# A change to a kernel

A Trainium2 kernel in raw Bass. Each change is traced through the code before it is run; then its result is given, and at the end why.

## The inputs

The reference program's inputs, by name, type and shape:

~~~text
x: float32 [16, 128, 256]
ctx_2048: float32 [16, 128, 256]
L0_attn_wq: float32 [256, 256]
L0_attn_wk: float32 [256, 256]
L0_attn_wv: float32 [256, 256]
L0_attn_wo: float32 [256, 256]
L0_attn_bern_u: float32 [1, 16]
L0_ffn_router_w: float32 [32, 256]
L0_ffn_e_bias: float32 [32]
L0_ffn_W_gate: float32 [32, 256, 128]
L0_ffn_W_up: float32 [32, 256, 128]
L0_ffn_W_down: float32 [32, 128, 256]
L0_ffn_shared_gate: float32 [256, 256]
L0_ffn_shared_up: float32 [256, 256]
L0_ffn_shared_down: float32 [256, 256]
L1_attn_W_key: float32 [64, 256]
L1_attn_W_value: float32 [64, 256]
L1_attn_W_output: float32 [256, 64]
L1_attn_W_shift: float32 [256, 256]
L1_attn_gate: float32 [256]
L1_attn_time_decay: float32 [64]
L1_attn_time_first: float32 [64]
L1_attn_ln_gamma: float32 [256]
L1_attn_ln_beta: float32 [256]
L1_ffn_router_w: float32 [256, 8]
L1_ffn_gate_up_w: float32 [8, 256, 256]
L1_ffn_down_w: float32 [8, 128, 256]
L1_ffn_shared_gate_w: float32 [256, 128]
L1_ffn_shared_up_w: float32 [256, 128]
L1_ffn_shared_down_w: float32 [128, 256]
~~~

## The kernel

This version passes the check below. Parts that the changes do not touch are left out, as marked.

~~~python
from contextlib import ExitStack
import concourse.bass as bass
from concourse import mybir
F32 = mybir.dt.float32
I32 = mybir.dt.int32
U32 = mybir.dt.uint32
ALU = mybir.AluOpType
ACT = mybir.ActivationFunctionType
AX = mybir.AxisListType
NB, T, D = 16, 128, 256
KT = D // 128
EPS = 1e-5
# ... lines 13 to 20 left out
CONST_AT, CONST_COLS = {}, 0
# ... lines 22 to 68 left out
EX1, TOP1, I1 = 8, 2, 128
EXS = EX1 + 1
REGION1 = NB * T + T
TILES1 = NB * TOP1 + EX1 - 1
ROWS1 = EX1 * REGION1 + (EX1 - 1) * T
ROW1 = D + 1
def await_count(eng, sem, count):
    if isinstance(count, int) and count <= 0:
        return
    eng.wait_ge(sem, count)
# ... lines 79 to 86 left out
        self.sem, self.base, self.n = sem, 0, 0
    def did(self, ins):
        ins.then_inc(self.sem, 1)
        self.n += 1
# ... lines 91 to 94 left out
def pipeline(eng, step, head, unroll, last_phase, count=None, per_step=0, total=NB,
             past=0, per_turn=None, begun=0, between=None):
# ... lines 97 to 114 left out
        count.base, count.n = base + turns * n0, 0
# ... lines 116 to 119 left out
def decoder_kernel(nc, A, out):
    with ExitStack() as ctx:
        def keep(name, shape, dt=F32):
            return ctx.enter_context(nc.sbuf_tensor(name, shape, dt))
        def sem(name):
            return ctx.enter_context(nc.semaphore(name))
        bank = ctx.enter_context(nc.psum_tensor("bank", [128, 8, 512], F32))
# ... lines 127 to 130 left out
        rstd = keep("rstd", [128, NB])
# ... lines 132 to 134 left out
        def table(name, rows=128):
            at, width = CONST_AT[name]
            return const[0:rows, at:at + width]
# ... lines 138 to 144 left out
        dve_chain, act_chain = Count(sem("dve_done")), Count(sem("act_done"))
# ... lines 146 to 157 left out
        c_e = keep("c_e", [128, 2, 2, 4, 2 * D])
# ... lines 159 to 161 left out
        c_sq = c_q1[:, 0].rearrange("p o m -> p (o m)")
# ... lines 163 to 169 stand in the diff
            "sT_in_psum", "e_ready", "vT_ready", "pv_done", "inv_ready", "att_ready", "h_ready", "sqc_ready",
# ... lines 171 to 173 left out
        def sb(name, shape, dt=F32):
            return scope.enter_context(nc.sbuf_tensor(name, shape, dt))
# ... lines 176 to 182 left out
        ones = table("ones")
# ... lines 184 to 203 left out
        a_vp = sb("a_vp", [NK0, H0, 32])
# ... lines 205 to 234 left out
        wgu = sb("wgu", [128, EXS, KT, 2 * I0])
# ... lines 236 to 244 left out
        RG = 4
# ... lines 246 to 252 left out
        r_top = sb("r_top", [128, RG, 8])
        r_topi = sb("r_topi", [128, RG, 8], U32)
# ... lines 255 to 284 left out
        slots_zero, y_zero, y_used = sem("slots_zero"), sem("y_zero"), sem("y_used")
# ... lines 286 to 320 left out
        (f_loaded, f_pe, f_h_ready, f_hT_in_psum, f_hT_ready, f_shift_in_psum, f_xs_ready, f_var_ready,
         f_rstd_ready, f_z_ready, f_zT_in_psum, f_zT_ready, f_kv_in_psum, f_k_ready, f_wkvx_ready,
         f_state_ready, f_out_in_psum, f_gate_exp, f_setup) = (sem(x) for x in (
             "f_loaded", "f_pe", "f_h_ready", "f_hT_in_psum", "f_hT_ready", "f_shift_in_psum",
             "f_xs_ready", "f_var_ready", "f_rstd_ready", "f_z_ready", "f_zT_in_psum", "f_zT_ready",
# ... lines 326 to 353 stand in the diff
        o_y = both[:, 0:NB * TOP1 * D].rearrange("p (b k d) -> p b k d", b=NB, k=TOP1)
        l_sig = m_sig[:, :, :].rearrange("p a b -> p (a b)")
        l_hid = [r_t[:, :, :, :].rearrange("p a b c -> p (a b c)"), m_wdn[:, :, :].rearrange("p a b -> p (a b)")]
# ... lines 357 to 362 left out
        xp1_dram = nc.dram_tensor("xp1_dram", (ROWS1, ROW1), F32).ap()
# ... lines 364 to 374 left out
        def stats(dve, count, b, ready=None, way=0):
# ... lines 376 to 379 left out
        def stats_part(dve, count, b, part, ready=None, way=0):
# ... lines 381 to 389 left out
        def pool_rstd(pool, b, done, stats_of=None, ready=None):
            await_count(pool, stats_of or stats_ready, done + b + 1)
# ... lines 392 to 476 left out
        def attn_scalar(act):
            nc.scalar.preload_act_table_set("natural_log_exp_and_others")
            count = act_chain
            def step(n, u, uses):
# ... lines 481 to 492 left out
                if live(n, 0):
# ... lines 494 to 496 left out
                    nc.scalar.copy(a_hT[:, p0], src).then_inc(a_hT_ready, 1)
                    nc.scalar.copy(a_hTk[:, p0, :, 0:SINK], src[:, :, 0:SINK]).then_inc(a_hT_ready, 1)
                    nc.scalar.copy(a_hTk[:, p0, :, SINK:NK0], src[:, :, REC0:T]).then_inc(a_hT_ready, 1)
                if live(n, 3):
                    act.wait_ge(a_s_shifted, n - 2)
                    nc.scalar.activation(a_p[:, p1], a_p[:, p1], ACT.Exp,
                                         scale=HD0 ** -0.5).then_inc(a_p_ready, 1)
                if live(n, 1):
                    act.wait_ge(a_qkv_in_psum, n)
                    await_count(act, a_vp_ready, 2 * (n - VBUF))
                    nc.scalar.copy(a_v[:, (u - 1) % VBUF, :], bank[0:NK0, 2, 0:D]).then_inc(a_v_ready, 1)
                if live(n, 5):
# ... lines 509 to 512 left out
                    nc.scalar.activation(a_inv[:, :], a_inv[:, :], ACT.Exp,
                                         scale=-1.0).then_inc(a_inv_ready, 1)
            pipeline(act, step, 8, 4, 5, count, 1)
        def attn_vector(dve):
            count = dve_chain
            def step(n, u, uses):
# ... lines 519 to 525 left out
                if live(n, 0):
                    dve.wait_ge(rstd_ready, n + 1)
                    await_count(dve, a_hT_in_psum, n - 1)
                    nc.vector.tensor_scalar(a_h[:, p0, :], x_sb[:, n, :], moments[:, n, 0:1],
                                            rstd[:, bass.ds(n, 1)], ALU.subtract, ALU.mult).then_inc(a_h_ready, 1)
# ... lines 531 to 553 left out
                if live(n, 3):
# ... lines 555 to 559 left out
                    nc.vector.tensor_tensor(
                        a_p[:, p1].rearrange("p (b h) k -> p b h k", b=4), s_bank,
                        a_max[:, :].rearrange("p (b h) -> p b h", b=4).unsqueeze(3)
                        .to_broadcast([128, 4, 4, NK0]), ALU.subtract).then_inc(a_s_shifted, 1)
# ... lines 564 to 581 left out
                if live(n, 1):
# ... lines 583 to 587 left out
                    half = HD0 // 2
# ... lines 589 to 593 left out
                    count.did(nc.vector.tensor_tensor(
                        a_cos[:, :].rearrange("p (h c) -> p h c", h=heads), raw,
                        rope_cos.unsqueeze(1).to_broadcast([128, heads, HD0]), ALU.mult))
                    count.sync(dve)
                    nc.vector.tensor_tensor(a_qk[:, p1, :], a_cos[:, :], a_rot[:, :],
                                            ALU.add).then_inc(a_qk_ready, 1)
# ... lines 600 to 606 stand in the diff
                        nc.vector.tensor_tensor(
                            a_vp[:, :, :].rearrange("p (j o) c -> p j o c", o=2)[
# ... lines 609 to 655 left out
        def cross0_tensor(pe, done):
# ... lines 657 to 716 left out
            pe.wait_ge(pad_ready, 3)
            for t in range(NB + 3):
# ... lines 719 to 722 left out
                if t >= 3:
                    pe.wait_ge(S["vT_ready"], 2 * (t - 2))
                    pe.wait_ge(S["e_ready"], HX * (t - 3) + 4)
                    if t == 3:
                        pe.wait_ge(x_ready, done)
# ... lines 728 to 741 left out
        def exps(act, b, c, banks, par, scale):
            for j in range(4):
# ... lines 744 to 746 left out
                nc.scalar.activation(c_e[:, b % 2, par, j, :], bank[:, banks[j], :], ACT.Exp,
                                     scale=scale).then_inc(cross["e_ready"], 1)
# ... lines 749 to 752 left out
        def inverse(act):
            act_chain.sync(act)
            nc.scalar.activation(c_inv[:, :], c_inv[:, :], ACT.Exp, scale=-1.0).then_inc(cross["inv_ready"], 1)
        def cross0_scalar(act):
            S = cross
            for t in range(NB + 4):
                if t >= 4:
                    inverse_log(act, t - 4, 0)
                if 1 <= t <= NB:
                    act.wait_ge(S["mT_in_psum"], t)
                    await_count(act, S["q1_ready"], t - 1)
# ... lines 764 to 769 stand in the diff
        def attend(dve, b, c, pv, done):
            dve.wait_ge(cross["inv_ready"], c + 1)
            await_count(dve, x_ready, done + b)
            nc.vector.tensor_tensor(c_att[:, :], bank[:, pv, 0:D], c_inv[:, :],
                                    ALU.mult).then_inc(cross["att_ready"], 1)
        def cross0_vector(dve, done):
            S, count = cross, dve_chain
            def row_max(t, par, j):
                dve.wait_ge(S["s_in_psum"], HX * t + 4 * par + j + 1)
                if par == 0 and j == 0:
                    dve.wait_ge(pad_ready, 3)
                    await_count(dve, S["mT_in_psum"], t - 1)
                at = parity_rows(par, j)
# ... lines 783 to 786 left out
            for t in range(NB + 4):
                b = t - 4
                for par in range(2):
                    for j in range(4):
# ... lines 791 to 794 left out
                        if b >= 0 and par == 1 and j < 3:
                            if j == 0:
                                dve.wait_ge(x_ready, done + b + 1)
# ... lines 798 to 813 left out
        def cross0_prepare(pool, b):
# ... lines 815 to 819 left out
            for par in range(2):
                nc.gpsimd.tensor_scalar(
                    c_k[:, b % 4, par, :], c_ctx[:, b % 2, :], table("parity")[:, par:par + 1],
                    table("one_row")[:, par:par + 1], ALU.mult, ALU.add).then_inc(S["k_ready"], 1)
# ... lines 824 to 836 left out
        def cross0_gpsimd(pool, rdone):
            S = cross
            for t in range(NB + 5):
                if 1 <= t <= NB:
# ... lines 841 to 843 left out
                    nc.gpsimd.tensor_tensor(
                        c_q1[:, (t - 1) % 2].rearrange("p o m -> p (o m)"),
                        c_qm[:, (t - 1) % 2].rearrange("p o m -> p (o m)"), c_mx[:, :],
                        ALU.subtract).then_inc(S["q1_ready"], 1)
# ... lines 848 to 886 left out
        def cross1_tensor(pe, done):
            S = cross
            def scores_T(t, par):
# ... lines 890 to 893 left out
                for half in range(2):
                    for j in range(4):
# ... lines 896 to 906 left out
                        mm = nc.tensor.matmul(
                            bank[:, ring1(t, 5 * par + j), half * D:half * D + D],
                            head_rows(c_kn[:, b % 2, half * 128:half * 128 + 128], j),
                            head_rows(c_qn[:, b % 2, par, :], j), start=True, stop=True,
                            tile_position=(32 * j, 0))
                        if half == 1:
                            mm.then_inc(S["sT_in_psum"], 1)
            pe.wait_ge(f_xs_ready, NB)
            pe.wait_ge(f_wkvx_ready, NB)
# ... lines 916 to 922 stand in the diff
                    scores_T(t, 0)
                if t < NB:
# ... lines 925 to 927 left out
                    nc.tensor.matmul(bank[:, ring1(t, 4), :], table("group_ones"), c_sq[:, :],
                                     start=True, stop=True).then_inc(S["ss_in_psum"], 1)
                if 3 <= t < NB + 3:
                    pe.wait_ge(S["vT_ready"], 2 * (NB + t - 2))
                    pe.wait_ge(S["e_ready"], HX * (NB + t - 3) + 4)
                    if t == 3:
                        pe.wait_ge(x_ready, done)
# ... lines 935 to 963 stand in the diff
                    act.wait_ge(S["ss_ready"], t)
# ... lines 965 to 967 left out
                if 1 <= t <= NB:
                    count.sync(act)
                    nc.scalar.activation(c_ss[:, :], c_ss[:, :], ACT.Exp,
                                         scale=-0.5).then_inc(S["inv_norm"], 1)
# ... lines 972 to 975 left out
                if 7 <= t < NB + 7:
# ... lines 977 to 989 stand in the diff
                    await_count(dve, S["unit_ready"], 3 * (t - 1))
                    nc.vector.tensor_scalar(
                        c_h[:, t % 2, :], x_sb[:, t, :], moments[:, t, 0:1], rstd[:, t:t + 1],
                        ALU.subtract, ALU.mult).then_inc(S["h_ready"], 1)
# ... lines 994 to 997 left out
                if 1 <= t <= NB:
# ... lines 999 to 1003 left out
                    for par in range(2):
                        nc.vector.scalar_tensor_tensor(
                            c_qn[:, p1, par, :], c_h[:, p1, :], table("parity")[:, par:par + 1],
# ... lines 1007 to 1011 left out
                                            ALU.max).then_inc(S["ss_ready"], 1)
# ... lines 1013 to 1037 stand in the diff
                    nc.gpsimd.tensor_copy(rows1[:, :, :, D], table("back_to1").rearrange("p (b k) -> p b k", k=TOP1)
                                          ).then_inc(back_to_ready, 1)
# ... lines 1040 to 1049 left out
                    residual(pool, t - 4, NB + t - 4)
                if 2 <= t < NB + 2:
# ... lines 1052 to 1061 stand in the diff
                    load_context(sp, t, NB + t, (cross["unit_ready"], 3 * (t - 1)))
                if t >= 1:
                    load_contextT(sp, t - 1, NB + t - 1)
        def shared_tensor(pe, done):
            def step(n, u, uses):
# ... lines 1067 to 1094 left out
                if live(n, 2):
                    pe.wait_ge(m_hidT_ready, n - 1)
                    await_count(pe, x_ready, done + n - 2)
# ... lines 1098 to 1105 left out
                    nc.tensor.matmul(rank, table("before"), r_chosen[:, :, :], start=True, stop=False)
# ... lines 1107 to 1116 left out
        def shared_scalar(act, done):
            def step(n, u, uses):
                if live(n, 1):
                    act.wait_ge(m_gu_in_psum, n)
                    await_count(act, m_hid_ready, n - 2)
                    nc.scalar.activation(m_sig[:, (u - 1) % 2, :], bank[:, SGU[(u - 1) % 2], 0:SH0],
                                         ACT.Sigmoid).then_inc(m_sig_ready, 1)
# ... lines 1124 to 1134 left out
                if live(n, 0):
                    act.wait_ge(m_logit_in_psum, n + 1)
                    await_count(act, r_taken, uses(RG, RG))
                    nc.scalar.activation(r_score[:, u % RG, :], bank[:, 1, 0:EX0],
                                         ACT.Sigmoid).then_inc(m_s_ready, 1)
# ... lines 1140 to 1142 left out
        def shared_vector(dve, done):
# ... lines 1144 to 1227 left out
            def step(n, u, uses):
                nonlocal experts
                if live(n, 0):
                    dve.wait_ge(rstd_ready, done + n + 1)
                    nc.vector.tensor_scalar(
                        rows[:, n, 0:D], x_sb[:, n, :], moments[:, n, 0:1],
                        rstd[:, bass.ds(n, 1)], ALU.subtract, ALU.mult).then_inc(m_h_ready, 1)
# ... lines 1235 to 1256 left out
            seq(nc.vector.memset(r_seen[:, :], 0.0))
# ... lines 1258 to 1264 stand in the diff
                    pool.wait_ge(m_slot_ready, b // RG + 1)
                    pool.wait_ge(m_h_ready, b + RG)
                for k in range(TOP0):
                    pool.indirect_dma_start(
                        out=xp_dram, out_offset=bass.IndirectOffsetOnAxis(ap=m_slot[:, b, k:k + 1], axis=0),
# ... lines 1270 to 1303 left out
        def expert_scalar(act):
            def step(n, u, uses):
# ... lines 1306 to 1310 left out
                if live(n, 2, EX0):
                    act.wait_ge(d_hidT_in_psum, n - 1)
                    await_count(act, d_y_in_psum, n - 3)
                    nc.scalar.copy(d_hidT[:, u % 2, :], bank[:, 2, 0:CAP]).then_inc(d_hidT_ready, 1)
                if live(n, 1, EX0):
                    act.wait_ge(d_gu_in_psum, n)
                    await_count(act, d_hid_ready, n - 1)
                    nc.scalar.activation(d_sig[:, :], bank[0:CAP, GU[(u - 1) % 2], 0:I0],
                                         ACT.Sigmoid).then_inc(d_sig_ready, 1)
# ... lines 1320 to 1432 left out
        def shift_scalar(act, done):
            count = act_chain
            def step(n, u, uses):
                p0, p1 = u % 2, (u - 1) % 2
                if live(n, 4):
# ... lines 1438 to 1440 left out
                    count.did(nc.scalar.activation(e, bank[0:NS, KV[p0], 0:T], ACT.Exp, bias=f_bias[:, 2:3],
                                                   scale=-1.0))
# ... lines 1443 to 1453 left out
                if live(n, 1):
# ... lines 1455 to 1457 left out
                    half = T // 2
                    nc.scalar.copy(f_hT[:, p1, :, 0:half], src[:, :, half:T]).then_inc(f_hT_ready, 1)
                    nc.scalar.copy(f_hT[:, p1, :, half:T], src[:, :, 0:half]).then_inc(f_hT_ready, 1)
            nc.scalar.preload_act_table_set("natural_log_exp_and_others")
            act.wait_ge(x_ready, done)
# ... lines 1463 to 1470 left out
            nc.scalar.activation(gate, gate, ACT.Exp, scale=-1.0).then_inc(f_gate_exp, 1)
# ... lines 1472 to 1474 left out
        def shift_vector(dve, done, rdone):
            count = dve_chain
            def step(n, u, uses):
                p0, p1 = u % 2, (u - 1) % 2
                if live(n, 3):
                    dve.wait_ge(f_rstd_ready, n - 2)
                    await_count(dve, f_zT_in_psum, n - 3)
                    nc.vector.tensor_scalar(
                        f_z[:, :], f_xs[:, p1, :], f_mom[:, p1, 0:1], f_rstd[:, p1:p1 + 1],
                        ALU.subtract, ALU.mult).then_inc(f_z_ready, 1)
                if live(n, 1):
                    dve.wait_ge(collect_rstd, n)
                    await_count(dve, f_hT_in_psum, n - 2)
                    nc.vector.tensor_scalar(
                        f_h[:, p1, :], x_sb[:, n - 1, :], moments[:, n - 1, 0:1],
                        rstd[:, bass.ds(n - 1, 1)], ALU.subtract, ALU.mult).then_inc(f_h_ready, 1)
# ... lines 1491 to 1524 left out
                if live(n, 5) and not live(n, 0):
                    dve.wait_ge(x_ready, done + n - 4)
                    stats(dve, count, n - 5)
                if live(n, 0):
                    dve.wait_ge(y_in[u % GB], 16 * uses(0, GB))
                    beside = live(n, 5)
                    for k in range(TOP0):
# ... lines 1532 to 1539 left out
                        if beside and k < 3:
                            if k == 0:
                                dve.wait_ge(x_ready, done + n - 4)
# ... lines 1543 to 1573 left out
                    pool_rstd(pool, n, 0, collect_stats, collect_rstd)
# ... lines 1575 to 1581 stand in the diff
        def route_logits(pe, r):
            pe.wait_ge(l_hT_ready, r + 1)
            for t in range(KT):
                mm = nc.tensor.matmul(bank[:, 3, D:D + EX1], l_hT[:, t, r, :], l_wr[:, t, :],
                                      start=(t == 0), stop=(t == KT - 1))
# ... lines 1587 to 1609 stand in the diff
            pe.wait_ge(l_hid_ready, g + 1)
            for q in range(2 * g, 2 * g + 2):
                await_count(pe, x_ready, done + 2 * (q - 1))
                for i in range(2):
                    b = 2 * (q % 2) + i
                    mm = nc.tensor.matmul(bank[:, (2, 5)[q % 2], i * D:i * D + D], l_hid[g % 2][:, b * T:b * T + T],
                                          wdn[:, EX1, :], start=True, stop=True)
                mm.then_inc(l_out_in_psum, 1)
        def keep_hT(act, r):
            act.wait_ge(l_hT_in_psum, r + 1)
            nc.scalar.copy(l_hT[:, :, r, :], bank[:, 3, 0:D].rearrange("p (t c) -> p t c", t=KT)
# ... lines 1621 to 1640 stand in the diff
            nc.vector.tensor_scalar(l_h[:, r % 2, :], x_sb[:, r, :], moments[:, r, 0:1], rstd[:, r:r + 1],
# ... lines 1642 to 1696 stand in the diff
            count.did(nc.vector.tensor_reduce(l_all[:, :], l_chosen[:, :, :].rearrange("p b e -> p e b"), AX.X,
# ... lines 1698 to 1707 stand in the diff
            else:
                ins.then_inc(l_seen_ready, 1)
        def shared_hidden(dve, g):
# ... lines 1711 to 1719 stand in the diff
            nc.vector.tensor_tensor(x_sb[:, 2 * q:2 * q + 2, :].rearrange("p b d -> p (b d)"), bank[:, (2, 5)[q % 2], :],
                                    x_sb[:, 2 * q:2 * q + 2, :].rearrange("p b d -> p (b d)"),
                                    ALU.add).then_inc(x_ready, 2)
        def plan_vector(dve):
            count = dve_chain
            tt, stt = nc.vector.tensor_tensor, nc.vector.scalar_tensor_tensor
# ... lines 1726 to 1734 stand in the diff
            seq(nc.vector.tensor_tensor_scan(l_tiles[:, 1, :], ones[:, 0:EX1], l_tiles[:, 0, :], 0.0,
                                             ALU.mult, ALU.add))
            seq(tt(l_past[:, :, :], table("tile").unsqueeze(2).to_broadcast([128, TILES1, EX1]),
                   l_tiles[:, 1, :].unsqueeze(1).to_broadcast([128, TILES1, EX1]), ALU.is_ge))
            seq(nc.vector.tensor_reduce(l_of[:, 0, :], l_past[:, :, :], AX.X, ALU.add))
            nc.vector.tensor_copy(l_expert[:, :], l_of[:, 0, :]).then_inc(l_plan_ready, 1)
            seq(tt(l_past[:, :, :], l_past[:, :, :],
                   l_tiles[:, 0, :].unsqueeze(1).to_broadcast([128, TILES1, EX1]), ALU.mult))
            seq(nc.vector.tensor_reduce(l_of[:, 1, :], l_past[:, :, :], AX.X, ALU.add))
            seq(stt(l_of[:, 1, :], l_of[:, 1, :], -float(T), table("tile_row"), ALU.mult, ALU.add))
# ... lines 1745 to 1751 stand in the diff
                    expert[n] = pe.value_load(l_expert[0:1, n:n + 1], min_val=0, max_val=EX1)
# ... lines 1753 to 1782 left out
        def tile_scalar(act):
            for n in range(TILES1 + 3):
# ... lines 1785 to 1790 left out
                if live(n, 1, TILES1):
                    act.wait_ge(d_gu_in_psum, c)
                    act.wait_ge(d_hid_ready, c - 2)
                    nc.scalar.activation(t_sig[:, (c - 1) % 2, :], bank[:, 6 + (c - 1) % 2, 0:I1],
                                         ACT.Sigmoid).then_inc(d_sig_ready, 1)
# ... lines 1796 to 1825 left out
        def combine_vector(dve, done):
            dve.wait_ge(x_ready, done)
            for q in range(NB // 2):
                dve.wait_ge(ring_in[q], 32 * EX0 // RING + 16)
                for k in range(TOP1):
                    if k:
                        dve_chain.sync(dve)
                    ins = nc.vector.tensor_tensor(x_sb[:, 2 * q:2 * q + 2, :], o_y[:, 2 * q:2 * q + 2, k, :],
                                                  x_sb[:, 2 * q:2 * q + 2, :], ALU.add)
                    if k < TOP1 - 1:
# ... lines 1836 to 1842 stand in the diff
                    out=xp1_dram, out_offset=bass.IndirectOffsetOnAxis(ap=l_slot[:, b, k:k + 1], axis=0),
                    in_=rows1[:, b, k, :], in_offset=None, bounds_check=ROWS1 - 1,
                    oob_is_err=False).then_inc(l_sent, 16)
        def tile_gpsimd(pool):
            for n in range(TILES1):
# ... lines 1848 to 1851 left out
                pool.indirect_dma_start(
                    out=back1_dram, out_offset=bass.IndirectOffsetOnAxis(ap=t_to[:, n % YBUF:n % YBUF + 1], axis=0),
# ... lines 1854 to 1867 stand in the diff
                sp.wait_ge(d_to_ready, c - XBUF + 1)
                first = sp.value_load(l_row[0:1, n:n + 1], min_val=0, max_val=ROWS1 - T)
                sp.dma_start(d_x[:, c % XBUF, 0:ROW1],
                             xp1_dram[bass.ds(first, T), :]).then_inc(d_x_in[c % XBUF], 16)
# ... lines 1872 to 1884 left out
        def load_router_inputs(sp):
            for t, name in ((m_wr, "routerT"), (m_wgu, "shared_guT"), (m_wdn, "shared_downT")):
# ... lines 1887 to 1900 stand in the diff
        def load_back(sp, b):
# ... lines 1902 to 1907 left out
        def load_shift_inputs(sp):
# ... lines 1909 to 1911 left out
            sp.dma_start(f_gate[:, 0, :], A["gate"].to_broadcast([128, D])).then_inc(f_loaded, 16)
# ... lines 1913 to 1945 left out
        def _(pool):
            nc.gpsimd.memset(minus_half[:, :], -0.5).then_inc(const_ready, 1)
            nc.gpsimd.memset(zero_eps[:, 0:1], 0.0).then_inc(const_ready, 1)
# ... lines 1949 to 1955 stand in the diff
            pool.wait_ge(pad_ready, 3)
# ... lines 1957 to 1967 left out
        def _(sp):
# ... lines 1969 to 1972 left out
                sp.dma_start(t, A[name].rearrange("(t p) o -> p t o", p=128)).then_inc(w_loaded, 16)
# ... lines 1974 to 1979 stand in the diff
            expert_sync(sp)
# ... lines 1981 to 1983 left out
            sp.dma_start(l_wr[:, :, :], A["router1"].rearrange("(t p) o -> p t o", p=128)
                         ).then_inc(l_loaded, 16)
            for t in range(KT):
                sp.dma_start(wgu[:, 0:EX1, t, :],
                             A["gate_up"][:, t * 128:(t + 1) * 128, :].rearrange("e p i -> p e i")
                             ).then_inc(l_loaded, 16)
            sp.dma_start(wgu[:, EX1], A["shared1_gu"].rearrange("(t p) i -> p t i", p=128)
                         ).then_inc(l_loaded, 16)
            sp.dma_start(wdn[:, 0:EX1, :], A["down"].rearrange("e p o -> p e o")).then_inc(l_loaded, 16)
            sp.dma_start(wdn[:, EX1, :], A["shared1_down"]).then_inc(l_loaded, 16)
# ... lines 1994 to 2036 left out
~~~

## The check

Each version is built for the chip and then run in the instruction-level simulator with its race detector on. The run must end, and the outputs must be finite and agree with the reference within bounds. A version can fail by a data race, a semaphore race, a deadlock, NaN or inf, wrong values, a read of memory that it has not written, or a refusal by the build. The simulator fills memory that was never written with NaN and refuses most reads of bytes that still belong to an earlier tile. The race detector takes semaphore waits and drains, with what follows from them, as order. Queue order serves between TensorE's matmuls and transposes, except in the row-tile case below; on another engine it does not order a compute instruction's write after an earlier compute instruction's read, whatever the distance. It also counts as data races, when nothing orders them, two engines on one PSUM bank and 32-partition quadrant, reads included; two matmuls from different row tiles of one tiling mode into one bank and quadrant; and two Pool instructions in which different Q7 cores both read or both write the same 16 partitions, the cores being counted from each operand's start partition. A wait on an engine's compute instruction covers its earlier compute instructions. Most reads of SBUF or PSUM bytes last written under another tensor's name are refused, padding included.

## Change 1, to the kernel above

~~~diff
--- before.py
+++ after.py
@@ -163,7 +163,7 @@
         c_ss = c_q1[:, 1].rearrange("p o m -> p (o m)")
         c_qn = c_k[:, 2:4]
         c_kn = c_k[:, 1]
-        pad_ready = sem("pad_ready")
+        pad_ready, a_vp_zero = sem("pad_ready"), sem("a_vp_zero")
         cross = {k: [sem(f"c_{k}{i}") for i in range(m)] for k, m in (("ctx_in", 2), ("vT_in", 2))}
         cross |= {k: sem(f"c_{k}") for k in (
             "k_ready", "qm_ready", "s_in_psum", "max_ready", "mT_in_psum", "mx_ready", "q1_ready",
@@ -326,28 +326,28 @@
              "f_kv_in_psum", "f_k_ready", "f_wkvx_ready", "f_state_ready", "f_out_in_psum", "f_gate_exp",
              "f_setup"))
         l_wr = sb("l_wr", [128, KT, EX1])
+        LG = 4
         XT, HIDT = (3, 4), (5, 2)
-        l_ranks = bank[:, 3, D + 32:D + 32 + RG * EX1].rearrange("p (b e) -> p b e", e=EX1)
+        l_ranks = bank[:, 3, D + 32:D + 32 + LG * EX1].rearrange("p (b e) -> p b e", e=EX1)
         l_totals = bank[:, 3, D + 16:D + 16 + EX1]
         l_h = m_hc
         l_hT = h_all[:, :, :].rearrange("p (t b) c -> p t (b c)", t=KT).rearrange("p t (b c) -> p t b c", b=NB)
         spare = c_max[:, :, :, :, :].rearrange("p a b c d -> p (a b c d)")
-        l_logit = spare[:, 0:64].rearrange("p (a b c) -> p a b c", a=2, b=RG)
-        l_prob = spare[:, 64:72].rearrange("p (b c) -> p b c", b=RG)
-        l_scale = spare[:, 72:80].rearrange("p (b c) -> p b c", b=RG)
-        l_pick = spare[:, 88:96].rearrange("p (b c) -> p b c", b=RG)
-        l_rank = spare[:, 96:104].rearrange("p (b c) -> p b c", b=RG)
+        l_logit = spare[:, 0:16 * LG].rearrange("p (a b c) -> p a b c", a=2, b=LG)
+        l_prob = spare[:, 64:64 + 2 * LG].rearrange("p (b c) -> p b c", b=LG)
+        l_scale = spare[:, 72:72 + 2 * LG].rearrange("p (b c) -> p b c", b=LG)
+        l_pick = spare[:, 88:88 + 2 * LG].rearrange("p (b c) -> p b c", b=LG)
+        l_rank = spare[:, 96:96 + 2 * LG].rearrange("p (b c) -> p b c", b=LG)
         l_tiles = spare[:, 104:120].rearrange("p (a b) -> p a b", a=2)
-        l_hot = spare[:, 128:192].rearrange("p (a b c) -> p a b c", a=RG, b=TOP1)
-        l_t = spare[:, 192:256].rearrange("p (a b c) -> p a b c", a=RG, b=TOP1)
+        l_hot = spare[:, 128:128 + 16 * LG].rearrange("p (a b c) -> p a b c", a=LG, b=TOP1)
+        l_t = spare[:, 192:192 + 16 * LG].rearrange("p (a b c) -> p a b c", a=LG, b=TOP1)
         l_over = spare[:, 256:384].rearrange("p (a b) -> p a b", a=EX1)
         l_past = spare[:, 384:696].rearrange("p (a b) -> p a b", a=TILES1)
         l_of = spare[:, 696:774].rearrange("p (a b) -> p a b", a=2)
-        l_chosen = spare[:, 774:806].rearrange("p (a b) -> p a b", a=RG)
+        l_chosen = spare[:, 774:774 + 8 * LG].rearrange("p (a b) -> p a b", a=LG)
         l_seen = sb("l_seen", [128, EX1])
         l_all = sb("l_all", [128, EX1])
         l_slot = sb("l_slot", [128, NB, TOP1], U32)
-        l_fill = sb("l_fill", [128, EX1], I32)
         l_expert = sb("l_expert", [128, TILES1], I32)
         l_row = sb("l_row", [128, TILES1], I32)
         rows1 = both[:, 0:NB * TOP1 * ROW1].rearrange("p (b k d) -> p b k d", b=NB, k=TOP1)
@@ -600,7 +600,7 @@
                 if live(n, 4):
                     count.sync(dve)
                     await_count(dve, a_o_in_psum, n - 4)
-                    dve.wait_ge(pad_ready, 1)
+                    dve.wait_ge(a_vp_zero, 1)
                     for odd in range(2):
                         pick = [x.rearrange("p (j o c) -> p j o c", o=2, c=HD0)[:, :, odd, :]
                                 for x in (a_add[:, :], a_v[:, u % VBUF, :])]
@@ -764,6 +764,8 @@
                     nc.scalar.copy(c_mx[:, :], bank[:, ring0(t - 1, 16), :]).then_inc(S["mx_ready"], 1)
                 if t >= 4:
                     inverse(act)
+                if t == 2:
+                    act.wait_ge(slots_zero, 16 * 9)
                 if 2 <= t < NB + 2:
                     for par in range(2):
                         exps(act, t - 2, t - 2, [ring0(t, 4 + 8 * par + j) for j in range(4)], par, DX ** -0.5)
@@ -916,7 +918,7 @@
             pe.wait_ge(f_hT_ready, 2 * NB)
             pe.wait_ge(f_zT_ready, NB)
             pe.wait_ge(l_loaded, 16 * 6)
-            for t in range(NB + 12):
+            for t in range(NB + 9):
                 if 7 <= t < NB + 7:
                     turn_rows(pe, t - 7)
                 if 2 <= t < NB + 2:
@@ -935,29 +937,32 @@
                     pe.wait_ge(S["att_ready"], NB + t - 3)
                     weigh(pe, t - 3, 0, 0, 4)
                     weigh(pe, t - 3, 0, 1, 4)
-                if t >= NB + 3 and (t - NB - 3) % 2 == 0 and t < NB + 11:
-                    shared_gate_up(pe, (t - NB - 3) // 2)
+                if t == NB + 3:
+                    shared_gate_up(pe, 0)
                 if 7 <= t < NB + 7:
                     route_logits(pe, t - 7)
+                if t == NB + 6:
+                    shared_gate_up(pe, 1)
                 if 2 <= t < NB + 2:
                     scores_T(t, 1)
-                if t >= 12 and t % RG == 0 and t < NB + 12:
-                    rank_rows(pe, t // RG - 3)
+                if chosen_at(t, 8):
+                    rank_rows(pe, (t - 8) // LG - 1)
                 if 3 <= t < NB + 3:
                     pe.wait_ge(S["e_ready"], HX * (NB + t - 3) + 8)
                     weigh(pe, t - 3, 1, 0, 4)
                     weigh(pe, t - 3, 1, 1, 4).then_inc(S["pv_done"], 1)
-                if t == NB + 9:
-                    count_rows(pe)
-                if t >= NB + 4 and (t - NB - 4) % 2 == 0:
-                    shared_down(pe, (t - NB - 4) // 2, done + NB)
+            count_rows(pe)
+            for g in range(NB // RG):
+                shared_down(pe, g, done + NB)
+                if g + 2 < NB // RG:
+                    shared_gate_up(pe, g + 2)
         def cross1_scalar(act):
             S, count = cross, act_chain
-            for t in range(NB + 11):
+            for t in range(NB + 9):
                 if t == NB + 4:
                     nc.scalar.preload_act_table(ACT.Sigmoid)
-                if t >= 12 and t % RG == 0:
-                    pick_probs(act, t // RG - 3)
+                if chosen_at(t, 8):
+                    pick_probs(act, (t - 8) // LG - 1)
                 if 4 <= t < NB + 4:
                     inverse_log(act, NB + t - 4, 4)
                 if 1 <= t <= NB:
@@ -977,13 +982,15 @@
                     keep_logits(act, t - 7)
                 if 2 <= t < NB + 2:
                     exps(act, t - 2, NB + t - 2, [ring1(t, 5 + j) for j in range(4)], 1, 5.0)
-                if t >= NB + 4 and (t - NB - 4) % 2 == 0:
-                    shared_sigmoid(act, (t - NB - 4) // 2)
+                if t in (NB + 4, NB + 7):
+                    shared_sigmoid(act, (t - NB - 4) // 3)
+            for g in range(2, NB // RG):
+                shared_sigmoid(act, g)
         def cross1_vector(dve, done, rdone):
             S, count = cross, dve_chain
             count.did(nc.vector.memset(l_seen[:, :], 0.0))
             count.sync(dve)
-            for t in range(NB + 13):
+            for t in range(NB + LG + 8):
                 b = t - 4 if t < NB + 4 else -1
                 if t < NB:
                     dve.wait_ge(rstd_ready, rdone + t + 1)
@@ -1013,25 +1020,24 @@
                 if b >= 0:
                     dve.wait_ge(x_ready, done + b + 1)
                     stats(dve, count, b)
-                if 13 <= t:
-                    weighted_rows(dve, t - 13)
-                if t >= 11 and t % RG == 3 and t < NB + 11:
-                    top_picks(dve, t // RG - 2)
-                if t >= 12 and t % RG == 0 and t < NB + 12:
-                    row_scales(dve, t // RG - 3)
-                    row_slots(dve, t // RG - 3)
-                if t >= NB + 4 and (t - NB - 4) % 2 == 0 and t < NB + 12:
-                    shared_hidden(dve, (t - NB - 4) // 2)
-                if t >= NB + 5 and (t - NB - 5) % 2 == 0 and t < NB + 11:
-                    shared_add(dve, t - NB - 5)
-                    shared_add(dve, t - NB - 4)
-                if t == NB + 9:
-                    plan_vector(dve)
-            for q in range(NB // 2 - 2, NB // 2):
-                shared_add(dve, q)
+                if chosen_at(t, 7):
+                    top_picks(dve, (t - 7) // LG - 1)
+                if chosen_at(t, 8):
+                    row_scales(dve, (t - 8) // LG - 1)
+                    row_slots(dve, (t - 8) // LG - 1)
+                if t >= LG + 8:
+                    weighted_rows(dve, t - LG - 8)
+                if t in (NB + 4, NB + 7):
+                    shared_hidden(dve, (t - NB - 4) // 3)
+            plan_vector(dve)
+            for g in range(NB // RG):
+                shared_add(dve, 2 * g)
+                shared_add(dve, 2 * g + 1)
+                if g + 2 < NB // RG:
+                    shared_hidden(dve, g + 2)
         def cross1_gpsimd(pool, rdone):
             S = cross
-            for t in range(NB + 14):
+            for t in range(NB + LG + 9):
                 if t == 2:
                     pool.wait_ge(y_used, NB)
                     pool.wait_ge(rows_sent, 16 * NB * TOP0)
@@ -1052,10 +1058,11 @@
                     weights_padded(pool, t - 2, NB + t - 2)
                 if 5 <= t < NB + 5:
                     pool_rstd(pool, t - 5, rdone + NB)
-                if t == 13:
+                if t == LG + 9:
                     pool.wait_ge(back_to_ready, 2)
-                if 14 <= t < NB + 14:
-                    send_rows(pool, t - 14)
+                    pool.wait_ge(slots_zero, 16 * 14)
+                if t >= LG + 9:
+                    send_rows(pool, t - LG - 9)
         def cross1_sync(sp):
             for t in range(NB + 1):
                 if t < NB:
@@ -1258,7 +1265,7 @@
             for n in range(NB + RG):
                 step(n, n, buffer_uses(n))
         def dispatch_gpsimd(pool):
-            pool.wait_ge(slots_zero, 16 * 6)
+            pool.wait_ge(slots_zero, 16 * 14)
             pool.wait_ge(back_to_ready, 1)
             for b in range(NB):
                 if b % RG == 0:
@@ -1575,7 +1582,7 @@
         def turn_rows(pe, r):
             pe.wait_ge(l_h_ready, r + 1)
             await_count(pe, l_logit_ready, r)
-            await_count(pe, l_slot_ready, (r - 2) // RG)
+            await_count(pe, l_slot_ready, (r - 2) // LG)
             for t in range(KT):
                 mm = nc.tensor.transpose(bank[:, 3, t * T:(t + 1) * T], l_h[:, r % 2, t * 128:(t + 1) * 128], ident)
             mm.then_inc(l_hT_in_psum, 1)
@@ -1587,23 +1594,23 @@
             mm.then_inc(l_logit_in_psum, 1)
         def rank_rows(pe, g):
             pe.wait_ge(l_hot_ready, g + 1)
-            pe.wait_ge(l_logit_ready, min(RG * g + 6, NB))
+            pe.wait_ge(l_logit_ready, min(LG * g + LG + 2, NB))
             nc.tensor.matmul(l_ranks, table("before"), l_chosen[:, :, :], start=True, stop=False)
-            for b in range(RG - 1):
-                nc.tensor.matmul(l_ranks[:, b + 1:RG, :], ones,
-                                 l_chosen[:, b:b + 1, :].to_broadcast([128, RG - 1 - b, EX1]),
+            for b in range(LG - 1):
+                nc.tensor.matmul(l_ranks[:, b + 1:LG, :], ones,
+                                 l_chosen[:, b:b + 1, :].to_broadcast([128, LG - 1 - b, EX1]),
                                  start=False, stop=False)
-            nc.tensor.matmul(l_ranks, ones, l_seen[:, :].unsqueeze(1).to_broadcast([128, RG, EX1]),
+            nc.tensor.matmul(l_ranks, ones, l_seen[:, :].unsqueeze(1).to_broadcast([128, LG, EX1]),
                              start=False, stop=True).then_inc(l_rank_in_psum, 1)
         def count_rows(pe):
             pe.wait_ge(l_seen_ready, 1)
             nc.tensor.matmul(l_totals, ones, l_seen[:, :], start=True, stop=True).then_inc(l_rank_in_psum, 1)
         def shared_gate_up(pe, g):
             pe.wait_ge(l_hT_ready, RG * g + RG)
-            await_count(pe, l_hid_ready, g)
+            await_count(pe, l_hid_ready, g - 1)
             for half in range(2):
                 for t in range(KT):
-                    mm = nc.tensor.matmul(bank[:, half, :], wgu[:, EX1, t, half * I1:half * I1 + I1],
+                    mm = nc.tensor.matmul(bank[:, 6 * (g % 2) + half, :], wgu[:, EX1, t, half * I1:half * I1 + I1],
                                           l_hT[:, t, RG * g:RG * g + RG, :], start=(t == 0), stop=(t == KT - 1))
             mm.then_inc(l_gu_in_psum, 1)
         def shared_down(pe, g, done):
@@ -1621,20 +1628,24 @@
                            ).then_inc(l_hT_ready, 1)
         def keep_logits(act, r):
             act.wait_ge(l_logit_in_psum, r + 1)
-            await_count(act, l_hot_ready, r // RG - 1)
-            nc.scalar.copy(l_logit[:, r // RG % 2, r % RG, :], bank[:, 3, D:D + EX1]).then_inc(l_logit_ready, 1)
+            await_count(act, l_hot_ready, r // LG - 1)
+            nc.scalar.copy(l_logit[:, r // LG % 2, r % LG, :], bank[:, 3, D:D + EX1]).then_inc(l_logit_ready, 1)
+        def exp_probs(g):
+            return LG * g + LG + 8 < NB + 4
+        def chosen_at(t, lag):
+            return t >= LG + lag and (t - LG - lag) % LG == 0 and t < NB + lag
         def pick_probs(act, g):
             act.wait_ge(l_top_ready, g + 1)
             await_count(act, l_scale_ready, g)
-            if g < 2:
-                nc.scalar.activation(l_prob[:, :, :], r_top[:, :, 0:TOP1], ACT.Exp, scale=-1.0
+            if exp_probs(g):
+                nc.scalar.activation(l_prob[:, :, :], r_top[:, 0:LG, 0:TOP1], ACT.Exp, scale=-1.0
                                      ).then_inc(l_prob_ready, 1)
             else:
-                nc.scalar.activation(l_prob[:, :, :], r_top[:, :, 0:TOP1], ACT.Sigmoid).then_inc(l_prob_ready, 1)
+                nc.scalar.activation(l_prob[:, :, :], r_top[:, 0:LG, 0:TOP1], ACT.Sigmoid).then_inc(l_prob_ready, 1)
         def shared_sigmoid(act, g):
             act.wait_ge(l_gu_in_psum, g + 1)
             await_count(act, l_hid_ready, g)
-            nc.scalar.activation(l_sig[:, :], bank[:, 0, :], ACT.Sigmoid).then_inc(l_sig_ready, 1)
+            nc.scalar.activation(l_sig[:, :], bank[:, 6 * (g % 2), :], ACT.Sigmoid).then_inc(l_sig_ready, 1)
         def row_norm(dve, r, rdone):
             dve.wait_ge(rstd_ready, rdone + r + 1)
             await_count(dve, l_hT_in_psum, r - 1)
@@ -1642,55 +1653,55 @@
                                     ALU.subtract, ALU.mult).then_inc(l_h_ready, 1)
         def top_picks(dve, g):
             count = dve_chain
-            dve.wait_ge(l_logit_ready, RG * g + RG)
+            dve.wait_ge(l_logit_ready, LG * g + LG)
             await_count(dve, l_prob_ready, g)
             logit = l_logit[:, g % 2]
-            for b in range(RG):
+            for b in range(LG):
                 ins = nc.vector.max(r_top[:, b, :], logit[:, b, :])
-                if b < RG - 1:
+                if b < LG - 1:
                     count.did(ins)
             ins.then_inc(l_top_ready, 1)
             count.sync(dve)
             dve.wait_ge(l_top_ready, g + 1)
-            for b in range(RG):
+            for b in range(LG):
                 if b == 0:
                     hold(dve)
                 count.did(nc.vector.max_index(r_topi[:, b, :], r_top[:, b, :], logit[:, b, :]))
             count.sync(dve)
-            count.did(nc.vector.tensor_copy(l_pick[:, :, :], r_topi[:, :, 0:TOP1]))
+            count.did(nc.vector.tensor_copy(l_pick[:, :, :], r_topi[:, 0:LG, 0:TOP1]))
             count.sync(dve)
             await_count(dve, l_rank_in_psum, g)
             count.did(nc.vector.tensor_tensor(
-                l_hot[:, :, :, :], table("iota32")[:, 0:EX1].unsqueeze(1).unsqueeze(2).to_broadcast([128, RG, TOP1, EX1]),
-                l_pick[:, :, :].unsqueeze(3).to_broadcast([128, RG, TOP1, EX1]), ALU.is_equal))
+                l_hot[:, :, :, :], table("iota32")[:, 0:EX1].unsqueeze(1).unsqueeze(2).to_broadcast([128, LG, TOP1, EX1]),
+                l_pick[:, :, :].unsqueeze(3).to_broadcast([128, LG, TOP1, EX1]), ALU.is_equal))
             count.sync(dve)
             nc.vector.tensor_tensor(l_chosen[:, :, :], l_hot[:, :, 0, :], l_hot[:, :, 1, :],
                                     ALU.add).then_inc(l_hot_ready, 1)
         def row_scales(dve, g):
-            count, b0 = dve_chain, RG * g
+            count, b0 = dve_chain, LG * g
             dve.wait_ge(l_prob_ready, g + 1)
-            if g < 2:
+            if exp_probs(g):
                 count.did(nc.vector.tensor_scalar(l_prob[:, :, :], l_prob[:, :, :], 1.0, None, ALU.add))
                 count.sync(dve)
                 count.did(nc.vector.reciprocal(l_prob[:, :, :], l_prob[:, :, :]))
                 count.sync(dve)
-            await_count(dve, l_row_ready, TOP1 * RG * g)
+            await_count(dve, l_row_ready, TOP1 * LG * g)
             nc.vector.tensor_tensor(
-                l_scale[:, :, :], l_prob[:, :, :], rstd[:, b0:b0 + RG].unsqueeze(2).to_broadcast([128, RG, TOP1]),
+                l_scale[:, :, :], l_prob[:, :, :], rstd[:, b0:b0 + LG].unsqueeze(2).to_broadcast([128, LG, TOP1]),
                 ALU.mult).then_inc(l_scale_ready, 1)
         def weighted_rows(dve, b):
-            dve.wait_ge(l_scale_ready, b // RG + 1)
+            dve.wait_ge(l_scale_ready, b // LG + 1)
             if b == 0:
                 dve.wait_ge(back_to_ready, 2)
             for k in range(TOP1):
                 nc.vector.tensor_scalar(rows1[:, b, k, 0:D], x_sb[:, b, :], moments[:, b, 0:1],
-                                        l_scale[:, b % RG, k:k + 1], ALU.subtract,
+                                        l_scale[:, b % LG, k:k + 1], ALU.subtract,
                                         ALU.mult).then_inc(l_row_ready, 1)
         def row_slots(dve, g):
             count = dve_chain
             dve.wait_ge(l_rank_in_psum, g + 1)
             count.did(nc.vector.tensor_tensor(
-                l_t[:, :, :, :], l_hot[:, :, :, :], l_ranks.unsqueeze(2).to_broadcast([128, RG, TOP1, EX1]),
+                l_t[:, :, :, :], l_hot[:, :, :, :], l_ranks.unsqueeze(2).to_broadcast([128, LG, TOP1, EX1]),
                 ALU.mult))
             count.sync(dve)
             count.did(nc.vector.tensor_reduce(l_rank[:, :, :], l_t[:, :, :, :], AX.X, ALU.add))
@@ -1698,10 +1709,10 @@
                                               ALU.add))
             count.sync(dve)
             nc.vector.scalar_tensor_tensor(
-                l_slot[:, RG * g:RG * g + RG, :], l_pick[:, :, :], float(REGION1), l_rank[:, :, :],
+                l_slot[:, LG * g:LG * g + LG, :], l_pick[:, :, :], float(REGION1), l_rank[:, :, :],
                 ALU.mult, ALU.add).then_inc(l_slot_ready, 1)
             ins = nc.vector.tensor_tensor(l_seen[:, :], l_seen[:, :], l_all[:, :], ALU.add)
-            if RG * g + RG < NB:
+            if LG * g + LG < NB:
                 count.did(ins)
                 count.sync(dve)
                 dve.wait_ge(l_slot_ready, g + 1)
@@ -1711,9 +1722,9 @@
             count = dve_chain
             dve.wait_ge(l_sig_ready, g + 1)
             await_count(dve, l_out_in_psum, 2 * (g - 1))
-            count.did(nc.vector.tensor_tensor(l_sig[:, :], bank[:, 0, :], l_sig[:, :], ALU.mult))
+            count.did(nc.vector.tensor_tensor(l_sig[:, :], bank[:, 6 * (g % 2), :], l_sig[:, :], ALU.mult))
             count.sync(dve)
-            nc.vector.tensor_tensor(l_hid[g % 2], bank[:, 1, :], l_sig[:, :], ALU.mult).then_inc(l_hid_ready, 1)
+            nc.vector.tensor_tensor(l_hid[g % 2], bank[:, 6 * (g % 2) + 1, :], l_sig[:, :], ALU.mult).then_inc(l_hid_ready, 1)
         def shared_add(dve, q):
             dve.wait_ge(l_out_in_psum, q + 1)
             dve.wait_ge(l_row_ready, TOP1 * (2 * q + 2))
@@ -1726,9 +1737,7 @@
             def seq(ins):
                 count.did(ins)
                 count.sync(dve)
-            dve.wait_ge(l_rank_in_psum, NB // RG + 1)
-            stt(l_fill[:, :], table("iota32")[:, 0:EX1], float(REGION1), l_totals, ALU.mult, ALU.add
-                ).then_inc(l_plan_ready, 1)
+            dve.wait_ge(l_rank_in_psum, NB // LG + 1)
             seq(tt(l_over[:, :, :], l_totals.unsqueeze(2).to_broadcast([128, EX1, NB]),
                    table("tile_row")[:, 0:NB].unsqueeze(1).to_broadcast([128, EX1, NB]), ALU.is_gt))
             seq(nc.vector.tensor_reduce(l_tiles[:, 0, :], l_over[:, :, :], AX.X, ALU.add))
@@ -1745,7 +1754,7 @@
             stt(l_row[:, :], l_of[:, 0, :], float(REGION1), l_of[:, 1, :], ALU.mult, ALU.add
                 ).then_inc(l_plan_ready, 1)
         def tile_tensor(pe):
-            pe.wait_ge(l_plan_ready, 2)
+            pe.wait_ge(l_plan_ready, 1)
             expert = {}
             def chosen(n):
                 if n < TILES1:
@@ -1836,7 +1845,7 @@
                         dve_chain.did(ins)
                 ins.then_inc(x_ready, 2)
         def send_rows(pool, b):
-            pool.wait_ge(l_slot_ready, b // RG + 1)
+            pool.wait_ge(l_slot_ready, b // LG + 1)
             for k in range(TOP1):
                 pool.wait_ge(l_row_ready, TOP1 * b + k + 1)
                 pool.indirect_dma_start(
@@ -1854,14 +1863,8 @@
                     in_=t_y[:, n % YBUF, :], in_offset=None, bounds_check=TOP1 * NB * T - 1,
                     oob_is_err=False).then_inc(t_sent[n % 4], 16)
         def moe1_sync(sp):
-            sp.wait_ge(l_plan_ready, 1)
-            for e in range(EX1):
-                first = sp.value_load(l_fill[0:1, e:e + 1], min_val=0, max_val=EX1 * REGION1)
-                sp.dma_start(xp1_dram[bass.ds(first, T), :],
-                             xp1_dram[EX1 * REGION1:EX1 * REGION1 + T, :]).then_inc(l_loaded, 16)
-            sp.wait_ge(l_loaded, 16 * (6 + EX1))
             sp.wait_ge(l_sent, 16 * NB * TOP1)
-            sp.wait_ge(l_plan_ready, 3)
+            sp.wait_ge(l_plan_ready, 2)
             for n in range(TILES1):
                 c = EX0 + n
                 sp.wait_ge(d_xT_in_psum, c - XBUF + 1)
@@ -1887,14 +1890,20 @@
                 sp.dma_start(t[:, :, :], A[name].rearrange("(t p) o -> p t o", p=128)
                              ).then_inc(m_w_loaded, 16)
             sp.dma_start(m_bias[:, :], A["e_bias"].to_broadcast([128, EX0])).then_inc(m_w_loaded, 16)
+        def zero_regions(sp):
+            sp.wait_ge(pad_ready, 1)
+            flat = xp1_dram[:, :].rearrange("r d -> (r d)").rearrange("(p n) -> p n", p=128)
+            zero = c_e[:, 0].rearrange("p a b c -> p (a b c)")
+            for at in range(0, ROWS1 * ROW1 // 128, 4096):
+                width = min(4096, ROWS1 * ROW1 // 128 - at)
+                sp.dma_start(flat[:, at:at + width], zero[:, 0:width]).then_inc(slots_zero, 16)
         def zero_slots(sp):
             sp.wait_ge(y_zero, 1)
+            sp.wait_ge(slots_zero, 16 * 9)
             zero = g_y[:, :, :, :].rearrange("p b k d -> p (b k d)")
             for i in range(5):
                 sp.dma_start(xp_dram[i * 512:(i + 1) * 512, :].rearrange("(p r) d -> p (r d)", p=128),
                              zero[:, 0:4 * ROW]).then_inc(slots_zero, 16)
-            sp.dma_start(xp1_dram[EX1 * REGION1:ROWS1, :].rearrange("(p r) d -> p (r d)", p=128),
-                         zero[:, 0:(EX1 - 1) * ROW1]).then_inc(slots_zero, 16)
         def zero_back(sp, b):
             sp.dma_start(back_dram[b * 512:(b + 1) * 512, :].rearrange("(p r) d -> p (r d)", p=128),
                          g_y[:, b % GB].rearrange("p k d -> p (k d)")).then_inc(back_zero, 16)
@@ -1949,7 +1958,8 @@
             nc.gpsimd.memset(zero_eps[:, 1:2], EPS).then_inc(const_ready, 1)
             pool.wait_ge(const_ready, 3)
             attn_gpsimd(pool)
-            nc.gpsimd.memset(a_vp[:, :, :], 0.0).then_inc(pad_ready, 1)
+            nc.gpsimd.memset(a_vp[:, :, :], 0.0).then_inc(a_vp_zero, 1)
+            nc.gpsimd.memset(c_e[:, 0], 0.0).then_inc(pad_ready, 1)
             nc.gpsimd.memset(c_vT[:, :, :, :, :], 0.0).then_inc(pad_ready, 1)
             pool.wait_ge(pad_ready, 2)
             nc.gpsimd.memset(c_max[:, :, :, :, :], 0.0).then_inc(pad_ready, 1)
@@ -1974,6 +1984,7 @@
             sp.dma_start(bern[:, 0, :], A["bern_u"].to_broadcast([NK0, H0])).then_inc(w_loaded, 16)
             for q in range(1, 4):
                 load_x(sp, q)
+            zero_regions(sp)
             cross0_sync(sp)
             for e in range(RING):
                 load_expert(sp, e, e)
~~~

### Trace

1. Hunks in order.
 - New semaphore `a_vp_zero`.
 - `LG = 4` replaces `RG` in the layer-1 routing views; `l_fill` goes.
 - `attn_vector` waits on `a_vp_zero`.
 - `cross0_scalar` waits `slots_zero` 16 * 9 at t == 2.
 - `cross1_tensor` loop becomes NB + 9, with shared gate/up at two fixed trips and the rest after the loop. Picks are gated by `chosen_at`.
 - `cross1_scalar`, `cross1_vector` and `cross1_gpsimd` are rescheduled the same way.
 - `dispatch_gpsimd` waits 16 * 14.
 - Helpers use `LG`; `exp_probs` and `chosen_at` are new.
 - Shared gate/up alternates banks 0,1 and 6,7.
 - The plan loses the fill increment, so `l_plan_ready` thresholds drop by one.
 - `moe1_sync` loses the fill DMAs; `zero_regions` is added; `zero_slots` waits 16 * 9 and loses its xp1 DMA.
 - Pool memsets a_vp on `a_vp_zero` and `c_e[:, 0]` on `pad_ready`.

2. Does `pad_ready` still reach 3? Increments are now c_e, c_vT, then `wait_ge(pad_ready, 2)`, then c_max. That makes 3. The `attn_vector` writer of a_vp waits on its own semaphore, raised by the a_vp memset. `zero_regions` waits for 1, and the first increment comes from the c_e memset. All are Pool instructions in order, and a wait on one covers earlier ones, so the zero source is written.

3. How many DMAs does `zero_regions` issue? REGION1 = 2048 + 128 = 2176; ROWS1 = 17408 + 896 = 18304; ROW1 = 257. ROWS1 * ROW1 / 128 = 143 * 257 = 36751 elements a partition. Steps of 4096 start at 0, 4096, ..., 32768, which is 9 DMAs, the last of width 3983. `c_e[:, 0]` is 2 * 4 * 512 = 4096 elements, so every slice fits. The semaphore ends at 144. The nine share one semaphore, and the Trainium skill's DMA page warns that an intermediate count proves nothing, but the waits are for the full 144.

4. Can 144 be met by other increments? `zero_slots` waits for 144 itself before its five DMAs, so no. The total is 144 + 80 = 224 = 16 * 14, which both `dispatch_gpsimd` and `cross1_gpsimd` await.

5. Is the zero source overwritten too early? `exps(act, 0, ...)` at t == 2 writes `c_e[:, 0]`, and the `act.wait_ge(slots_zero, 16 * 9)` stands before it. At t == 3 the write is to `c_e[:, 1]`. SP issues `zero_regions` before `cross0_sync`, needing only Pool's memset, which follows `attn_gpsimd` as a_vp's did. No cycle shows in the printed lines.

6. The plan thresholds. `l_expert` raises `l_plan_ready` to 1 and `l_row` to 2. `tile_tensor` waits 1 and reads l_expert; `moe1_sync` waits 2 and reads l_row. Each matches. Zeros past each expert's rows are in xp1_dram from `zero_regions`, and the scatter comes after 224, so dropping the fill leaves the same bytes.

7. `chosen_at(t, lag)` returns `t >= LG + lag and (t - LG - lag) % LG == 0 and t < NB + lag`. Which groups does it admit? Routing needs NB / LG = 4 groups, g = 0..3.
 - Lag 7 (`top_picks`): t >= 11, step 4, t < 23 gives t = 11, 15, 19, hence g = (t - 7) // 4 - 1 = 0, 1, 2. Group 3 would be t = 23, and 23 < 23 is false.
 - Lag 8 (`pick_probs`, `row_scales`, `row_slots`, `rank_rows`): t >= 12, t < 24 gives 12, 16, 20, hence g = 0, 1, 2. Group 3 would be t = 24, and 24 < 24 is false.
 The removed conditions, `t < NB + 11` with t % 4 == 3 and `t < NB + 12` with t % 4 == 0, admitted 23 and 24.

8. Is group 3 issued anywhere else? After the PE loop stand `count_rows` and the shared work; after the ACT loop, `shared_sigmoid` for 2 and 3; after the DVE loop, `plan_vector`, `shared_add` and `shared_hidden`. None calls `top_picks`, `pick_probs`, `rank_rows`, `row_scales` or `row_slots`. The loop lengths do reach t = 24 on PE and ACT (NB + 9 = 25 trips), so only the predicate drops it.

9. What waits for group 3? DVE runs t = 0..27 (NB + LG + 8 = 28). From t = 12 it calls `weighted_rows(dve, t - 12)`. At t = 12, b = 0 needs `l_scale_ready` 1, issued just above it by `row_scales(0)`. At t = 20, b = 8 needs 3, given by `row_scales(2)`. At t = 24, b = 12 runs `dve.wait_ge(l_scale_ready, 12 // 4 + 1)`, which is 4. The only incrementer is `row_scales`, run three times. The value stays 3 and DVE stops for ever.

10. The other engines also stop. `count_rows` on PE waits `l_seen_ready` 1, which is raised only in the `else` of `if LG * g + LG < NB`, that is at g = 3. `send_rows(pool, 12)` waits `l_slot_ready` 4, which stays at 3. SP waits `l_sent` 16 * 32, never reached. Each wait is unconditional, so no schedule avoids the stall.

11. Could a conflict come before? Shared gate/up g = 0 goes to banks 0,1 at t = 19 as before. Group 1 goes to banks 6,7 at t = 22, on the wait `l_hT_ready` 8. In the same trip, earlier on PE, `turn_rows(15)` waits `l_h_ready` 16, which comes after every row's stats and residual. By then the softmax reads of the score banks are past. The `ring1` definition is left out, but this order covers its readers. `shared_hidden(0)` at t = 20 and (1) at t = 23 meet `shared_sigmoid` at t = 20 and 23. `l_sig` reuse is guarded by `await_count(act, l_hid_ready, g)`.

12. Other operands: with LG = 4 all `spare` slices have their old sizes (64, 8, 8, 8, 8, 64, 64, 32), and `r_top[:, 0:LG]` is the whole buffer. `exp_probs` gives true for pick trips 12 and 16, false for 20, before which Sigmoid is loaded at t = 20 = NB + 4, as with `g < 2`.

13. Weighing: the zeroing path, counts and banks close. The missing fourth routing group is certain on every schedule and leaves DVE, PE, Pool and SP waiting on counts that no instruction supplies. The forecast is a deadlock, first met at DVE's `l_scale_ready` wait for 4 at t = 24 or at PE's `l_seen_ready` wait.

Verdict before the run: it deadlocks (chance of passing: 3 in 100).

### Result

The version deadlocked.

~~~text
DeadlockException: Deadlock detected!
simulate(): machine quiescent with 21 timeline(s) still parked — deadlock:
  core 0 I-12844: parked on SemWait { wait: SyncWait { sync_type: semaphore, id: 244, ant_name: Some("l_scale_ready"), wait_mode: sem_ge_imm, wait_value: Some(4), wait_reg: None }, receive_overhead_ns: 7 }
  core 0 I-14640: parked on SemWait { wait: SyncWait { sync_type: semaphore, id: 248, ant_name: Some("l_slot_ready"), wait_mode: sem_ge_imm, wait_value: Some(4), wait_reg: None }, receive_overhead_ns: 8 }
  core 0 I-15301: parked on SemWait { wait: SyncWait { sync_type: semaphore, id: 251, ant_name: Some("l_sent"), wait_mode: sem_ge_imm, wait_value: Some(512), wait_reg: None }, receive_overhead_ns: 0 }
[cut]
~~~

## Trying a fix

Steps 7 to 10 found it: the parked waits for `l_scale_ready` 4, `l_slot_ready` 4 and `l_sent` 512 all lack group 3. The message is cut after these. `chosen_at` must admit the trip `NB + lag`; mending it there serves all its callers.

~~~diff
--- before.py
+++ after.py
@@ -1634,5 +1634,5 @@
             return LG * g + LG + 8 < NB + 4
         def chosen_at(t, lag):
-            return t >= LG + lag and (t - LG - lag) % LG == 0 and t < NB + lag
+            return t >= LG + lag and (t - LG - lag) % LG == 0 and t <= NB + lag
         def pick_probs(act, g):
             act.wait_ge(l_top_ready, g + 1)
~~~

Group 3 now runs at t = 23 and 24. PE and ACT have 25 trips, DVE has 28, and `keep_logits(act, 15)` precedes at t = 22. `l_scale_ready` and `l_slot_ready` reach 4, the `else` raises `l_seen_ready`, and the sends reach 512. The new risk is code never yet run: the shared work after the loops on banks 0, 1, 6 and 7, and the tiles fed by `zero_regions`. The printed waits order these, so a pass is likely. Chance of passing: 85 in 100.

The patched version passed the check.

The run confirms that the one-character bound lets every wait be met, and the shared work and tiles after it also pass; the patched version was not run on a chip. The patch cures the fault: it issues the missing fourth group and adds no order. It gives up nothing of the change. The callers share the helper, and the printed code shows no other place to mend.

## Why change 1 failed

The rule comes from the code: a wait for a count is met only by instructions actually issued. Group g is called at t = LG * g + LG + lag, so the last group falls at t = NB + lag, the one trip that `t < NB + lag` excludes. Before the change, `t < NB + 11` and `t < NB + 12` admitted it. A chip would hang too: the hang page of the Trainium skill lists unsatisfiable semaphore waits as a cause (not run).

The trace in hindsight. Step 7 decided it by listing the admitted trips, and steps 9 and 10 drew the stalled waits from it; all three hold. Recounted: 18304 / 128 * 257 = 36751, nine zeroing DMAs, 144 + 80 = 224. The later 80 cannot disturb the waits for 144, because SP waits for the full 144 before it issues them. Step 5 rested partly on left-out lines ("No cycle shows in the printed lines"), and step 11 on the left-out `ring1`. The patched version passes with the zeroing path, its two thresholds and banks 6 and 7 unchanged, which settles those doubts for the simulator.

To carry over. When repeated loop conditions are folded into one helper with a group size and a lag, list every trip it admits and check that the last group is among them. Then compare each semaphore's total with the largest value waited for.
